# A change to a kernel

A Trainium2 kernel in Tile for eight cores. Each change is traced through the code before it is run; then its result is given, and at the end why.

## The inputs

The reference program's inputs, by name, type and shape, before any split over the cores:

~~~text
x: bfloat16 [32, 512, 512]
adj: bfloat16 [32, 512, 512]
L0_gnn_Wq: bfloat16 [512, 512]
L0_gnn_bq: bfloat16 [512]
L0_gnn_Wk: bfloat16 [512, 512]
L0_gnn_bk: bfloat16 [512]
L0_gnn_Wv: bfloat16 [512, 512]
L0_gnn_bv: bfloat16 [512]
L0_gnn_Wo: bfloat16 [512, 512]
L0_gnn_bo: bfloat16 [512]
L0_gnn_gamma: bfloat16 [512]
L0_gnn_beta: bfloat16 [512]
L1_gnn_fc_w: bfloat16 [512, 512]
L1_gnn_fc_b: bfloat16 [512]
L1_gnn_q_w: bfloat16 [1, 512]
L1_gnn_q_b: bfloat16 [1]
L1_gnn_k_w: bfloat16 [1, 512]
L1_gnn_k_b: bfloat16 [1]
~~~

## The kernel

This version passes the check below.

~~~python
import contextlib
import itertools
import concourse.bass as bass
import concourse.tile as tile
from concourse import mybir
from concourse.libnrt import PhysicalAddress, get_dma_mask_from_physical
from concourse.masks import make_identity
from concourse.replica_groups import logical_to_physical_core_id
F32 = mybir.dt.float32
BF = mybir.dt.bfloat16
AF = mybir.ActivationFunctionType
ALU = mybir.AluOpType
PSUM = bass.MemoryType.PSUM
NB, N, D, H, DK = 4, 512, 512, 8, 64
R_MIN, R_MAX = 1e-18, 1e20
LN_EPS, ADJ_MIN, NEG, SLOPE = 1e-5, 1e-8, 1e9, 0.01
CORE = ("core_a", "core_b", "hbm")
def input_shard_spec():
    return {"x": (CORE, None, None), "adj": (CORE, None, None)}
def kernel(tc, ins, outs):
    nc = tc.nc
    out = outs[0]
    recv = [nc.dram_tensor(f"recv{i}", [7, 128, D], BF) for i in range(4 * NB)]
    with (
        tc.sbuf_pool(name="const", bufs=1) as cp,
        tc.sbuf_pool(name="io", bufs=2) as iop,
        tc.sbuf_pool(name="xtp", bufs=4) as xtp,
        tc.sbuf_pool(name="atr", bufs=3) as atr,
        tc.sbuf_pool(name="l0", bufs=2) as l0,
        tc.sbuf_pool(name="obp", bufs=4) as obp,
        tc.sbuf_pool(name="atp", bufs=3) as atp,
        tc.sbuf_pool(name="xep", bufs=4) as xep,
        tc.sbuf_pool(name="l1", bufs=2) as l1,
        tc.sbuf_pool(name="hp", bufs=1) as hpool,
        tc.sbuf_pool(name="ep", bufs=3) as ep,
        tc.sbuf_pool(name="mm", bufs=2) as mmp,
        tc.sbuf_pool(name="small", bufs=2) as sp,
        tc.tile_pool(name="psqk", bufs=2, space=PSUM) as psqk,
        tc.tile_pool(name="psm", bufs=4, space=PSUM) as psm,
    ):
        nc.scalar.preload_act_table_set("natural_log_exp_and_others")
        pid = nc.sync.partition_id()
        eps = cp.tile([128, 1], F32, name="eps")
        nc.vector.memset(eps[:], LN_EPS)
        warm = cp.tile([128, 512], BF, name="warm")
        nc.vector.memset(warm[:], 0.0)
        wps = psqk.tile([128, 2, 512], F32, name="qk")
        for _ in range(12):
            nc.tensor.matmul(wps[:, 0, :], warm[:, 0:128], warm[:], start=True, stop=True)
        ident = cp.tile([128, 128], BF, name="ident")
        make_identity(nc, ident[:])
        def load_x(b):
            xs = iop.tile([128, 4, D], BF, name="xs")
            nc.sync.dma_start(out=xs[:], in_=ins["x"][b].rearrange("(t p) d -> p t d", p=128))
            return xs
        def load_a(b):
            aj = iop.tile([128, 4, N], BF, name="aj")
            nc.sync.dma_start(out=aj[:], in_=ins["adj"][b].rearrange("(t p) d -> p t d", p=128))
            return aj
        def load_w(name, tag):
            w = l1.tile([128, 4, D], BF, name=tag)
            nc.sync.dma_start(out=w[:], in_=ins[name][:, :].rearrange("(t p) d -> p t d", p=128))
            return w
        def col_bias(src, name):
            t = cp.tile([128, 4], BF, name="cb_" + name)
            nc.sync.dma_start(out=t[:], in_=src.rearrange("(t p) -> p t", p=128))
            return t
        def row_bc(src, name):
            t = cp.tile([128, src.shape[0]], BF, name="rb_" + name)
            nc.sync.dma_start(out=t[:], in_=src.unsqueeze(0).broadcast_to([128, src.shape[0]]))
            return t
        def tr_chunk(pool, src, dst, j2, post=None):
            ps = pool.tile([128, 2, 512], BF, name="ps")
            for jj in range(2):
                for i in range(4):
                    j = 2 * j2 + jj
                    nc.tensor.transpose(ps[:, jj, i * 128:(i + 1) * 128], src[:, i, j * 128:(j + 1) * 128], ident[:])
            o = dst[:, 2 * j2:2 * j2 + 2, :]
            if post is None:
                nc.vector.tensor_copy(o, ps[:])
            else:
                post(o, ps[:], 2 * j2)
        def mm4(ps, lhs, rhs):
            for c in range(4):
                nc.tensor.matmul(ps, lhs(c), rhs(c), start=c == 0, stop=c == 3)
        ones2 = cp.tile([2, 128], BF, name="ones2")
        nc.vector.memset(ones2[:], 1.0)
        link = []
        wT = {}
        C = {}
        B = [dict() for _ in range(NB)]
        def flip_w(key, name):
            wT[key] = l1.tile([128, 4, D], BF, name="A") if key == "f0" else cp.tile([128, 4, D], BF, name="T_" + key)
            nc.sync.dma_start_transpose(out=wT[key][:], in_=ins[name][:, :])
        def flip_x(b):
            B[b]["xT"] = xtp.tile([128, 4, N], BF, name="xT")
            nc.sync.dma_start_transpose(out=B[b]["xT"][:], in_=ins["x"][b])
        def flip_a(b):
            B[b]["ajT"] = atr.tile([128, 4, N], BF, name="ajT")
            nc.sync.dma_start_transpose(out=B[b]["ajT"][:], in_=ins["adj"][b])
        def proj(b, pool, flip=False):
            s = B[b]
            if flip:
                nc.vector.tensor_scalar_max(s["ajT"][:], s["ajT"][:], ADJ_MIN)
            else:
                s["xT"] = xtp.tile([128, 4, N], BF, name="xT")
                for j2 in range(2):
                    tr_chunk(pool, s["xs"], s["xT"], j2)
                    yield
            s["qT"] = l0.tile([128, 4, N], BF, name="qT")
            s["kT"] = l0.tile([128, 4, N], BF, name="kT")
            s["V"] = V = l0.tile([128, 4, H, DK + 1], BF, name="V")
            nc.gpsimd.memset(V[:, :, :, DK:DK + 1], 1.0)
            if not flip:
                s["ajT"] = atr.tile([128, 4, N], BF, name="ajT")
            def qk(o):
                for (w, dst, bias, scale) in (("q", s["qT"], C["bq8"], 0.125), ("k", s["kT"], C["bkf"], 1.0)):
                    ps = pool.tile([128, 512], F32, name="ps")
                    mm4(ps[:], lambda c: wT[w][:, c, o * 128:(o + 1) * 128], lambda c: s["xT"][:, c, :])
                    nc.scalar.activation(dst[:, o, :], ps[:], AF.Identity, bias=bias[:, o:o + 1], scale=scale)
                    yield
            yield from qk(0)
            if not flip:
                for j2 in range(2):
                    tr_chunk(pool, s["aj"], s["ajT"], j2, post=lambda o, i, j: nc.vector.tensor_scalar_max(o, i, ADJ_MIN))
                    yield
            for t in range(4):
                ps = pool.tile([128, 512], F32, name="ps")
                mm4(ps[:], lambda c: s["xT"][:, c, t * 128:(t + 1) * 128], lambda c: wT["v"][:, c, :])
                nc.scalar.copy(V[:, t, :, 0:DK], ps[:].rearrange("p (h d) -> p h d", h=H))
                yield
            for o in range(1, 4):
                yield from qk(o)
        def pv_half(b, hp, e, half):
            s = B[b]
            h = 2 * hp + e
            E = s["E", hp]
            if half == 0:
                s["pv"] = psm.tile([128, 4, DK + 1], F32, name="ps")
                if e == 0:
                    s["O", hp] = l0.tile([128, 4, 128], BF, name="O")
            pv, O, rall = s["pv"], s["O", hp], s["r"]
            for qt in (2 * half, 2 * half + 1):
                for kt in range(4):
                    nc.tensor.matmul(pv[:, qt, :], E[:, kt, e, qt * 128:(qt + 1) * 128], s["V"][:, kt, h, :], start=kt == 0, stop=kt == 3)
            if half == 1:
                with tc.high_priority():
                    nc.vector.reciprocal(rall[:, h, :], pv[:, :, DK])
                    nc.vector.tensor_tensor(O[:, :, e * DK:(e + 1) * DK], pv[:, :, 0:DK],
                                            rall[:, h, :].unsqueeze(2).broadcast_to([128, 4, DK]), ALU.mult)
        def out_tr(b, hp):
            s = B[b]
            if hp == 0:
                s["OT"] = l0.tile([128, 4, N], BF, name="OT")
            ps = psm.tile([128, 512], BF, name="ps")
            for t in range(4):
                nc.tensor.transpose(ps[:, t * 128:(t + 1) * 128], s["O", hp][:, t, :], ident[:])
            nc.vector.tensor_copy(s["OT"][:, hp, :], ps[:])
        def scores(b, hp, kt):
            s = B[b]
            if hp == 0 and kt == 0:
                s["r"] = sp.tile([128, H, 4], F32, name="rall")
            if kt == 0:
                s["E", hp] = ep.tile([128, 4, 2, N], BF, name="E")
            E = s["E", hp]
            ps = psqk.tile([128, 2, 512], F32, name="qk")
            for e in range(2):
                r = slice(64 * e, 64 * e + 64)
                nc.tensor.matmul(ps[:, e, :], s["kT"][r, hp, kt * 128:(kt + 1) * 128], s["qT"][r, hp, :], start=True, stop=True)
            nc.scalar.activation(E[:, kt], ps[:], AF.Exp)
            eng = nc.vector
            eng.tensor_tensor(E[:, kt], E[:, kt], s["ajT"][:, kt, :].unsqueeze(1).broadcast_to([128, 2, N]), ALU.mult)
        def check_sums(b):
            r = B[b]["r"][:].rearrange("p h t -> p (h t)")
            lo = sp.tile([128, 32], F32, name="lo")
            nc.vector.tensor_scalar(lo[:], r, R_MIN, None, ALU.is_ge)
            hi = sp.tile([128, 32], F32, name="hi")
            nc.vector.scalar_tensor_tensor(hi[:], r, R_MAX, lo[:], ALU.is_le, ALU.mult, accum_out=okc[:, b:b + 1])
        def safe_attention(b):
            s = B[b]
            L = hpool.tile([128, 4, N], F32, name="hh")
            nc.vector.tensor_scalar_max(L[:], s["aj"][:], ADJ_MIN)
            nc.scalar.activation(L[:], L[:], AF.Ln)
            s["r"] = sp.tile([128, H, 4], F32, name="rall")
            for hp in range(4):
                s["E", hp] = E = ep.tile([128, 4, 2, N], BF, name="E")
                for e in range(2):
                    r = slice(64 * e, 64 * e + 64)
                    P = l1.tile([128, 4, N], BF, name="A")
                    top = sp.tile([128, 4], F32, name="top")
                    for t in range(4):
                        ps = psqk.tile([128, 2, 512], F32, name="qk")
                        nc.tensor.matmul(ps[:, 0, :], s["qT"][r, hp, t * 128:(t + 1) * 128], s["kT"][r, hp, :], start=True, stop=True)
                        lg = mmp.tile([128, N], F32, name="kq")
                        nc.vector.tensor_tensor_reduce(lg[:], ps[:, 0, :], L[:, t, :], 1.0, -3.0e38, ALU.add, ALU.max, top[:, t:t + 1])
                        nc.vector.tensor_scalar_mul(top[:, t:t + 1], top[:, t:t + 1], -1.0)
                        nc.scalar.activation(P[:, t, :], lg[:], AF.Exp, bias=top[:, t:t + 1])
                    for j2 in range(2):
                        tr_chunk(psm, P, E[:, :, e, :], j2)
                    pv_half(b, hp, e, 0)
                    pv_half(b, hp, e, 1)
                out_tr(b, hp)
        def attention_step(g):
            if g < 16 * NB and g % 2 == 0:
                scores(g // 16, g // 4 % 4, g % 4)
                scores(g // 16, g // 4 % 4, g % 4 + 1)
            if 0 <= g - 5 < 16 * NB:
                u = g - 5
                pv_half(u // 16, u // 4 % 4, u // 2 % 2, u % 2)
            if g >= 20 and (g - 20) % 16 == 1 and g // 16 - 1 < NB:
                check_sums(g // 16 - 1)
            if g >= 10 and (g - 10) % 4 == 0 and (g - 10) // 4 < 4 * NB:
                u = (g - 10) // 4
                out_tr(u // 4, u % 4)
        def route(src, dst):
            a, d = logical_to_physical_core_id(src), logical_to_physical_core_id(dst)
            return get_dma_mask_from_physical(a, d), d
        def send(dst, whole, src, sem):
            cc = link[0]
            for arm in tc.SwitchCoreId([mybir.EngineType.Pool], n=128):
                rank, base = arm.logical % 8, arm.logical - arm.logical % 8
                mask, d = route(arm.logical, base)
                pa = PhysicalAddress.from_phys(d, node_id=arm.node_id_4)
                if rank:
                    cc.remote_dma(dst[rank - 1], src, remote_sem=sem, pid=pa.pnc, routing_id=pa.rid, dma_engine_mask=mask)
                else:
                    inc = sum(bin(route(base + r, base)[0]).count("1") for r in range(1, 8))
                    cc.wait_entry_barrier(synchronizes=[])
                    cc.wait_inc(sem, inc, acquire=whole)
        def residual(b):
            s = B[b]
            s["xe"] = []
            for t in range(4):
                xe = xep.tile([128, D], F32, name="xe")
                nc.gpsimd.tensor_tensor(xe[:], s["xs"][:, t, :], C["boe"][:], ALU.add)
                s["xe"].append(xe)
        def idle_pe(n):
            ps = psm.tile([128, 512], F32, name="ps")
            for _ in range(n):
                nc.tensor.matmul(ps[:], warm[:, 0:128], warm[:], start=True, stop=True)
        def residual_in(b, t):
            s = B[b]
            if t % 2 == 0:
                s.setdefault("hp", []).append(psqk.tile([128, 2, 512], F32, name="qk"))
            h = s["hp"][t // 2][:, t % 2, :]
            nc.tensor.matmul(h, ident[:], s["xs"][:, t, :], start=True, stop=False)
            nc.tensor.matmul(h, ones2[:], C["boe2"][:], start=False, stop=False)
            for c in range(2):
                residual_wo(b, t, c)
        def residual_wo(b, t, c):
            s = B[b]
            h = s["hp"][t // 2][:, t % 2, :]
            nc.tensor.matmul(h, s["OT"][:, c, t * 128:(t + 1) * 128], wT["o"][:, c, :], start=False, stop=c == 3)
        def mask(b):
            s = B[b]
            s["tm"] = []
            for t in range(4):
                tm = xep.tile([128, N], F32, name="tm")
                nc.gpsimd.tensor_scalar(tm[:], s["aj"][:, t, :], -1.0, NEG, ALU.add, ALU.mult)
                s["tm"].append(tm)
        def post_a(b, pool):
            s = B[b]
            last = b + 1 == NB
            mask(b)
            OT = s["OT"]
            qk1 = sp.tile([128, 4, 2], F32, name="qk1")
            def row_logits():
                pl = pool.tile([128, 4, 4], F32, name="ps")
                for t in range(4):
                    for c in range(8):
                        src = OT if c < 4 else s["xT"]
                        nc.tensor.matmul(pl[:, t, :], src[:, c % 4, t * 128:(t + 1) * 128], C["wv"][:, c, :], start=c == 0, stop=c == 7)
                return pl
            def add_logits(pl):
                nc.vector.tensor_tensor(qk1[:], pl[:, :, 0:2], C["hc"][:].unsqueeze(1).broadcast_to([128, 4, 2]), ALU.add)
                nc.vector.tensor_tensor(qk1[:], pl[:, :, 2:4], qk1[:], ALU.add)
            st = sp.tile([128, 4, 6], F32, name="st")
            mv = sp.tile([128, 4, 2], F32, name="mv")
            rstd = sp.tile([128, 4], F32, name="rstd")
            nmr = sp.tile([128, 4], F32, name="nmr")
            s["z"] = z = l1.tile([128, 4, D], BF, name="z")
            s["rs"] = rs = l1.tile([128, 4, D], BF, name="rs")
            def scale_rows(ts):
                nc.scalar.activation(rstd[:, ts], mv[:, ts, 1], AF.Ln, bias=eps[:])
                nc.scalar.activation(rstd[:, ts], rstd[:, ts], AF.Exp, scale=-0.5)
            def normalize(t, h):
                nc.scalar.activation(z[:, t, :], h, AF.Identity, bias=nmr[:, t:t + 1], scale=rstd[:, t:t + 1])
                if not last:
                    shortcut(t)
            s["short"] = set()
            s["shortcut"] = lambda t: shortcut(t)
            def shortcut(t):
                s["short"].add(t)
                nc.gpsimd.tensor_tensor(rs[:, t, :], z[:, t, :], C["gam"][:], ALU.mult)
                nc.gpsimd.tensor_tensor(rs[:, t, :], rs[:, t, :], C["c0"][:], ALU.add)
            def shift_rows(ts):
                nc.vector.scalar_tensor_tensor(nmr[:, ts], mv[:, ts, 0], -1.0, rstd[:, ts], ALU.mult, ALU.mult)
            if last:
                hs = [s["hp"][t // 2][:, t % 2, :] for t in range(4)]
                for t in range(4):
                    residual_wo(b, t, 3)
                pl = row_logits()
                yield
                for t in range(4):
                    nc.vector.bn_stats(st[:, t, :], hs[t])
                    if t == 1:
                        add_logits(pl)
                    if t == 3:
                        for i in range(4):
                            nc.vector.bn_aggr(mv[:, i, :], st[:, i, :])
                    yield
                scale_rows(slice(0, 4))
            else:
                add_logits(row_logits())
                hh = hpool.tile([128, 4, D], F32, name="hh")
                yield
                for t in range(4):
                    ps = pool.tile([128, 512], F32, name="ps")
                    mm4(ps[:], lambda c: OT[:, c, t * 128:(t + 1) * 128], lambda c: wT["o"][:, c, :])
                    nc.vector.tensor_tensor(hh[:, t, :], ps[:], s["xe"][t][:], ALU.add)
                    nc.vector.bn_stats(st[:, t, :], hh[:, t, :])
                    nc.vector.bn_aggr(mv[:, t, :], st[:, t, :])
                    scale_rows(slice(t, t + 1))
                    shift_rows(slice(t, t + 1))
                    normalize(t, hh[:, t, :])
                    yield
            nc.vector.tensor_tensor(qk1[:], qk1[:], rstd[:].unsqueeze(2).broadcast_to([128, 4, 2]), ALU.mult)
            nc.vector.tensor_tensor(qk1[:], qk1[:], C["cst"][:].unsqueeze(1).broadcast_to([128, 4, 2]), ALU.add)
            kh = sp.tile([128, 2, 2, 4], BF, name="kh")
            nc.vector.tensor_copy(kh[:, 0], qk1[:].rearrange("p t v -> p v t"))
            nc.vector.tensor_tensor(kh[:, 1], qk1[:].rearrange("p t v -> p v t"), kh[:, 0], ALU.subtract)
            if last:
                shift_rows(slice(0, 4))
                for t in range(4):
                    normalize(t, hs[t])
            yield
            def key_rows(kb, first):
                for t in range(4):
                    for i in range(2):
                        nc.tensor.matmul(kb[:, t * 128:(t + 1) * 128], kh[:, i, 1, t:t + 1].broadcast_to([128, 128]), ident[:], start=first and i == 0, stop=i == 1 and (first or t == 3))
            if not last:
                kb = pool.tile([128, 512], F32, name="ps")
                key_rows(kb, True)
                kbs = hpool.tile([128, N], F32, name="kbs")
                nc.scalar.copy(kbs[:], kb[:])
            s["A"] = A = l1.tile([128, 4, N], BF, name="A")
            mx = sp.tile([128, 4], F32, name="mx")
            nm = sp.tile([128, 4], F32, name="nm")
            ss = sp.tile([128, 4], F32, name="ss")
            s["rr"] = rr = sp.tile([128, 4], F32, name="rr")
            kqs = {}
            def pair_sum(t):
                if t == 2:
                    kqs["tile"] = psqk.tile([128, 2, 512], F32, name="qk")
                if t < 2:
                    ps = pool.tile([128, 512], F32, name="ps")
                    kqs[t] = ps[:]
                else:
                    kqs[t] = kqs["tile"][:, t - 2, :]
                for i in range(2):
                    nc.tensor.matmul(kqs[t], ident[:], kh[:, i, 0, t:t + 1].broadcast_to([128, 512]), start=i == 0, stop=False)
                key_rows(kqs[t], False)
            def softmax(t):
                if last:
                    kq = kqs[t]
                else:
                    kqt = mmp.tile([128, N], F32, name="kq")
                    kq = kqt[:]
                    nc.scalar.activation(kq, kbs[:], AF.Identity, bias=qk1[:, t, 0:1])
                m = mmp.tile([128, N], F32, name="m")
                nc.vector.tensor_tensor_reduce(m[:], kq, s["tm"][t][:], -1.0, 3.0e38, ALU.add, ALU.min, mx[:, t:t + 1])
                nc.vector.scalar_tensor_tensor(m[:], m[:], SLOPE, m[:], ALU.mult, ALU.min)
                nc.vector.scalar_tensor_tensor(nm[:, t:t + 1], mx[:, t:t + 1], SLOPE, mx[:, t:t + 1], ALU.mult, ALU.min)
                nc.scalar.activation(A[:, t, :], m[:], AF.Exp, bias=nm[:, t:t + 1], scale=-1.0, accum_out=ss[:, t:t + 1])
            def recip(t):
                nc.vector.reciprocal(rr[:, t:t + 1], ss[:, t:t + 1])
            s["softmax"], s["recip"] = softmax, recip
            if last:
                for t in range(4):
                    pair_sum(t)
                    if t == 1:
                        yield
            yield
        def post_b(b, pool):
            s = B[b]
            last = b + 1 == NB
            z, rs, A, rr, sm = s["z"], s["rs"], s["A"], s["rr"], s["softmax"]
            AT, GT = {}, {}
            def tr(t):
                ps = pool.tile([128, 4, 128], BF, name="ps")
                for c in range(4):
                    nc.tensor.transpose(ps[:, c, :], A[:, t, c * 128:(c + 1) * 128], ident[:])
                AT[t] = atp.tile([128, 4, 128], BF, name="AT")
                nc.vector.tensor_copy(AT[t][:], ps[:])
            def gt(t):
                ps = pool.tile([128, 4, 128], F32, name="ps")
                for hc in range(4):
                    mm4(ps[:, hc, :], lambda c: z[:, c, hc * 128:(hc + 1) * 128], lambda c: AT[t][:, c, :])
                GT[t] = atp.tile([128, 4, 128], BF, name="GT")
                with tc.high_priority():
                    nc.scalar.copy(GT[t][:], ps[:])
            def fin(t):
                if t not in s["short"]:
                    s["shortcut"](t)
                s["recip"](t)
                ps = pool.tile([128, 512], F32, name="ps")
                mm4(ps[:], lambda c: GT[t][:, c, :], lambda c: wT["f"][:, c, :])
                ob = obp.tile([128, D], BF, name="ob")
                nc.vector.scalar_tensor_tensor(ob[:], ps[:], rr[:, t:t + 1], rs[:, t, :], ALU.mult, ALU.add)
                sl = slice(t * 128, (t + 1) * 128)
                to = out[NB:, :, :].rearrange("(r b) n d -> r b n d", b=NB)[:, b, sl, :]
                sem = link[0].sems[link[1](b, t)]
                nc_out = lambda o, i: nc.sync.dma_start(out=o, in_=i, cond=pid == 0)
                landing = (link[2] or {}).get((b, t))
                if landing:
                    send([x[:, i, :] for x in landing for i in range(x.shape[1])], [x[:] for x in landing], ob[:], sem)
                else:
                    whole = recv[4 * b + t][:, :, :]
                    send([recv[4 * b + t][r, :, :] for r in range(7)], [whole], ob[:], sem)
                nc_out(out[b, sl, :], ob[:])
                if landing:
                    r0 = 0
                    for x in landing:
                        n = min(x.shape[1], 7 - r0)
                        nc_out(to[r0:r0 + n].rearrange("r n d -> n r d"), x[:, 0:n, :])
                        r0 += n
                else:
                    nc_out(to, whole)
            if b + 1 < NB:
                order = [(sm, 0), (sm, 1), (sm, 2), (sm, 3), (tr, 0), (tr, 1), (gt, 0), (tr, 2), (gt, 1), (fin, 0), (tr, 3), (gt, 2), (fin, 1), (gt, 3), (fin, 2), (fin, 3)]
            else:
                order = [(sm, 0), (sm, 1), (tr, 0), (sm, 2), (gt, 0), (tr, 1), (gt, 1), (sm, 3), (tr, 2), (fin, 0), (tr, 3), (gt, 2), (fin, 1), (gt, 3), (fin, 2), (fin, 3)]
            for f, t in order:
                f(t)
                yield
        def late_prep(pool):
            gcf = cp.tile([128, 4], F32, name="gcf")
            nc.vector.tensor_copy(gcf[:], C["gc"][:])
            wT["f"] = cp.tile([128, 4, D], BF, name="T_f")
            for c in range(4):
                nc.gpsimd.tensor_scalar(wT["f"][:, c, :], wT["f0"][:, c, :], gcf[:, c:c + 1], 0.0, ALU.mult, ALU.add)
            C["ones"] = ones = cp.tile([128, 1], BF, name="ones")
            nc.vector.memset(ones[:], 1.0)
            wgb = l1.tile([128, 2, D], F32, name="rs")
            msum = cp.tile([128, 2], F32, name="msum")
            for i, nm in enumerate(("q", "k")):
                ps = pool.tile([128, 512], F32, name="ps")
                mm4(ps[:], lambda c: C["w1" + nm][:, c:c + 1].broadcast_to([128, 128]), lambda c: C["wfn"][:, c, :])
                nc.vector.scalar_tensor_tensor(wgb[:, i, :], ps[:], 1.0, C["gam"][:], ALU.mult, ALU.mult, accum_out=msum[:, i:i + 1])
                yield
            C["boe"] = boe = cp.tile([128, D], F32, name="boe")
            C["boe2"] = boe2 = cp.tile([2, D], BF, name="boe2")
            ps = pool.tile([128, 512], F32, name="ps")
            mm4(ps[:], lambda c: C["bv"][:, c:c + 1].broadcast_to([128, 128]), lambda c: wT["o"][:, c, :])
            nc.vector.tensor_tensor(boe[:], ps[:], C["bo"][:], ALU.add)
            hl = cp.tile([2, D], BF, name="hl")
            nc.vector.tensor_copy(hl[:], boe[0:2, :])
            nc.vector.tensor_tensor(boe2[:], boe[0:2, :], hl[:], ALU.subtract)
            nc.vector.tensor_copy(boe2[0:1, :], hl[0:1, :])
            yield
            c1 = mmp.tile([128, D], F32, name="m")
            ps = pool.tile([128, 512], F32, name="ps")
            mm4(ps[:], lambda c: C["btc"][:, c:c + 1].broadcast_to([128, 128]), lambda c: wT["f0"][:, c, :])
            nc.vector.tensor_tensor(c1[:], ps[:], C["fcb"][:], ALU.add)
            C["c0"] = c0 = cp.tile([128, D], F32, name="c0")
            nc.gpsimd.tensor_tensor(c0[:], c1[:], C["bet"][:], ALU.add)
            nc.vector.tensor_scalar_mul(msum[:], msum[:], 1.0 / D)
            wgh = l1.tile([128, 2, 2, D], BF, name="A")
            for i in range(2):
                nc.gpsimd.tensor_tensor(wgb[:, i, :], wgb[:, i, :], msum[:, i:i + 1].broadcast_to([128, D]), ALU.subtract)
                nc.gpsimd.tensor_copy(wgh[:, 0, i], wgb[:, i, :])
                nc.gpsimd.tensor_tensor(wgh[:, 1, i], wgb[:, i, :], wgh[:, 0, i], ALU.subtract)
            yield
            yield
            C["wv"] = wv = cp.tile([128, 8, 4], BF, name="wv")
            C["hc"] = hc = cp.tile([128, 2], F32, name="hc")
            C["cst"] = cst = cp.tile([128, 2], F32, name="cst")
            for i, nm in enumerate(("q", "k")):
                junk = mmp.tile([128, D], F32, name="kq")
                nc.vector.scalar_tensor_tensor(junk[:], C["wr" + nm][:], 1.0, c1[:], ALU.mult, ALU.mult, accum_out=cst[:, i:i + 1])
                nc.vector.tensor_tensor(cst[:, i:i + 1], cst[:, i:i + 1], C["b1" + nm][:], ALU.add)
                yield
                junk = mmp.tile([128, D], F32, name="kq")
                nc.vector.scalar_tensor_tensor(junk[:], wgb[:, i, :], 1.0, boe[:], ALU.mult, ALU.mult, accum_out=hc[:, i:i + 1])
                yield
            for _ in range(3):
                yield
            ps = pool.tile([128, 4, 4], F32, name="ps")
            for c in range(4):
                for v in range(4):
                    nc.tensor.matmul(ps[:, c, v:v + 1], wgh[0:1, v // 2, v % 2, c * 128:(c + 1) * 128], ones[0:1, :], start=True, stop=True)
            nc.vector.tensor_copy(wv[:, 4:8, :], ps[:])
            yield
            yield
            yield
            ps = pool.tile([128, 4, 2], F32, name="ps")
            for c in range(4):
                for n in range(8):
                    o, hl = n // 2, n % 2
                    nc.tensor.matmul(ps[:, c, :], C["won"][:, o, c * 128:(c + 1) * 128], wv[:, 4 + o, 2 * hl:2 * hl + 2], start=n == 0, stop=n == 7)
            nc.vector.tensor_copy(wv[:, 0:4, 0:2], ps[:])
            nc.vector.tensor_tensor(wv[:, 0:4, 2:4], ps[:], wv[:, 0:4, 0:2], ALU.subtract)
            yield
        flip_x(0)
        flip_w("q", "L0_gnn_Wq")
        flip_w("k", "L0_gnn_Wk")
        bq = col_bias(ins["L0_gnn_bq"][:], "bq")
        bk = col_bias(ins["L0_gnn_bk"][:], "bk")
        flip_a(0)
        flip_w("v", "L0_gnn_Wv")
        C["bq8"] = cp.tile([128, 4], F32, name="bq8")
        nc.vector.tensor_scalar_mul(C["bq8"][:], bq[:], 0.125)
        C["bkf"] = cp.tile([128, 4], F32, name="bkf")
        nc.vector.tensor_copy(C["bkf"][:], bk[:])
        flip_w("f0", "L1_gnn_fc_w")
        flip_w("o", "L0_gnn_Wo")
        C["wfn"] = load_w("L1_gnn_fc_w", "rs")
        C["bv"] = col_bias(ins["L0_gnn_bv"][:], "bv")
        C["gc"] = col_bias(ins["L0_gnn_gamma"][:], "gc")
        C["btc"] = col_bias(ins["L0_gnn_beta"][:], "btc")
        C["bo"] = row_bc(ins["L0_gnn_bo"][:], "bo")
        C["gam"] = row_bc(ins["L0_gnn_gamma"][:], "gam")
        C["bet"] = row_bc(ins["L0_gnn_beta"][:], "bet")
        C["fcb"] = row_bc(ins["L1_gnn_fc_b"][:], "fcb")
        for nm in ("q", "k"):
            C["w1" + nm] = col_bias(ins[f"L1_gnn_{nm}_w"][0], "w1" + nm)
            C["wr" + nm] = row_bc(ins[f"L1_gnn_{nm}_w"][0], "wr" + nm)
            C["b1" + nm] = row_bc(ins[f"L1_gnn_{nm}_b"][:], "b1" + nm)
        C["won"] = load_w("L0_gnn_Wo", "z")
        def load(b):
            if b < NB:
                B[b]["xs"] = load_x(b)
                B[b]["aj"] = load_a(b)
        def chain(*gens):
            for g in gens:
                yield from g
        group = dict(replica_groups=[list(range(8))], shared_outs=[r[:, :, :] for r in recv])
        okc = cp.tile([128, NB], F32, name="okc")
        flags = cp.tile([128, 8, 16], BF, name="flags")
        mine = cp.tile([128, 16], BF, name="mine")
        with tc.manual_schedule(engines={mybir.EngineType.PE}), contextlib.ExitStack() as stack:
            tok = cp.tile([128, 2], BF, name="tok")
            early = dict(group, shared_outs=[r[:, :, :] for r in recv[:4 * NB - 8]] + [tok[:]])
            pj = proj(0, psm, True)
            next(pj)
            next(pj)
            flip_x(1)
            flip_a(1)
            load(0)
            load(1)
            flip_x(2)
            flip_a(2)
            flip_x(3)
            plan = [[] for _ in range(16 * NB + 6)]
            def place(gen, steps):
                for g in steps:
                    plan[g].append(gen)
            for b in range(NB):
                base = 16 * b
                place(pj, [0, 0, 1, 1, 2, 2, 3, 3, 4, 5] if b == 0 else [base + o for o in (0, 2, 4, 6, 7, 9)])
                if b + 1 < NB:
                    pj = proj(b + 1, psm, True)
                    place(pj, [base + o for o in (7, 9, 11, 12, 14, 15)])
            place(late_prep(psm), [6 + k for k in range(16)])
            pa, pb = {}, {}
            for b in range(NB):
                pa[b], pb[b] = post_a(b, psm), post_b(b, psm)
            for b in range(NB - 2):
                place(chain(pa[b], pb[b]), [16 * b + 23 + r for r in (0, 0, 1, 2, 3, 3, 6, 6, 7, 8, 9, 9, 10, 10, 11, 11, 11, 12, 12, 12, 13, 13, 14)])
            place(pa[NB - 2], [16 * NB - 9 + r for r in (0, 0, 1, 2, 3, 3, 9)])
            place(pb[NB - 2], [16 * NB - 9 + r for r in (9, 9, 10, 10)])
            for g, gens in enumerate(plan):
                attention_step(g)
                for gen in gens:
                    next(gen, None)
                if g == 16:
                    flip_a(3)
                if g == 32:
                    nc.vector.tensor_copy(tok[:, 0:1], B[3]["ajT"][:, 3, N - 1:N])
                    nc.vector.tensor_copy(tok[:, 1:2], B[0]["A"][:, 3, 0:1])
                    cc = stack.enter_context(tc.collective(**early, sems=4 * NB - 8, alternate_barrier_sems=True))
                    link[:] = [cc, lambda b, t: 4 * b + t, None]
                if g in (22, 28, 44):
                    residual((g - 12) // 16)
                if g in (23, 29):
                    B[2 + (g == 29)]["xs"] = load_x(2 + (g == 29))
                if g in (24, 40):
                    B[2 + (g == 40)]["aj"] = load_a(2 + (g == 40))
                for t in {16 * NB + 2: (0,), 16 * NB + 3: (1,), 16 * NB + 4: (2,), 16 * NB + 5: (3,)}.get(g, ()):
                    residual_in(NB - 1, t)
            for t in range(4):
                if t == 2:
                    attention_step(16 * NB + 6)
                residual_wo(NB - 1, t, 2)
            land = {}
            for t in range(4):
                pool, tag = (ep, "E") if t < 3 else (hpool, "hh")
                land[NB - 1, t] = [pool.tile([128, 8, D], BF, name=tag)]
                pool, tags = (l0, ("qT", "kT")) if t < 2 else (atr, ("ajT", "ajT")) if t < 3 else (iop, ("xs", "aj"))
                land[NB - 2, t] = [pool.tile([128, 4, D], BF, name=tag) for tag in tags]
            stack.close()
            late = [x[:] for tiles in land.values() for x in tiles] + [flags[:]]
            cc = stack.enter_context(tc.collective(replica_groups=[list(range(8))], shared_outs=late, sems=9, alternate_barrier_sems=True))
            link[:] = [cc, lambda b, t: 4 * (b - NB + 2) + t, land]
            nc.vector.tensor_scalar(mine[:], okc[:, 0:1].broadcast_to([128, 16]), -1.0, 32.0 * NB, ALU.mult, ALU.add)
            for b in range(1, NB):
                nc.vector.tensor_tensor(mine[:], mine[:], okc[:, b:b + 1].broadcast_to([128, 16]), ALU.subtract)
            inc = cc.remote_dma_broadcast_einops(flags[:], mine[:], remote_sem=cc.sems[8], repeat="R p f -> S p R f")
            cc.wait_inc(cc.sems[8], inc, acquire=[flags[:]])
            bad = cp.tile([128, 1], mybir.dt.int32, name="bad")
            def count_unsafe():
                tot = cp.tile([128, 2], F32, name="tot")
                nc.vector.tensor_reduce(tot[:, 0:1], flags[:].rearrange("p r f -> p (r f)"), mybir.AxisListType.X, ALU.add)
                totb = cp.tile([128, 1], BF, name="totb")
                nc.vector.tensor_copy(totb[:], tot[:, 0:1])
                ps = psm.tile([128, 512], F32, name="ps")
                nc.tensor.matmul(ps[:, 0:1], totb[:].broadcast_to([128, 128]), C["ones"][:], start=True, stop=True)
                nc.vector.tensor_scalar_min(bad[:], ps[:, 0:1], 1.0)
            stack.enter_context(tc.manual_schedule(engines={mybir.EngineType.DVE, mybir.EngineType.Pool}))
            a3, p2, p3 = pa[NB - 1], pb[NB - 2], pb[NB - 1]
            for gen in (p2, a3, a3, a3, p2, p2, a3, a3, p2, p2, a3, p2, p2, 0, p2, a3, p3, p2, 1, p3, a3, p2, p3, p3, p2, 2, p3, p3, p2, p3, p3, 3):
                if isinstance(gen, int):
                    B[NB - 1]["shortcut"](gen)
                else:
                    next(gen)
            assert next(a3, None) is None and next(p2, None) is None
            for _ in p3:
                pass
            count_unsafe()
        unsafe = nc.values_load(bad[0:1, 0:1], min_val=0, max_val=1)
        with tc.If(unsafe > 0):
            with tc.collective(**group, sems=4 * NB, alternate_barrier_sems=True) as cc:
                link[:] = [cc, lambda b, t: 4 * b + t, None]
                for b in range(NB):
                    load(b)
                    for _ in proj(b, psm):
                        pass
                    safe_attention(b)
                    if b + 1 < NB:
                        residual(b)
                    else:
                        B[b]["hp"] = []
                        for t in range(4):
                            residual_in(b, t)
                            residual_wo(b, t, 2)
                    for _ in chain(post_a(b, psm), post_b(b, psm)):
                        pass
~~~

## The check

Each version is built for the chip and then run in the instruction-level simulator with its race detector on. The run must end, and the outputs must be finite and agree with the reference within bounds. A version can fail by a data race, a semaphore race, a deadlock, NaN or inf, wrong values, a read of memory that it has not written, or a refusal by the build. The simulator fills memory that was never written with NaN and refuses most reads of bytes that still belong to an earlier tile. Tile gives a tile its slot at its first write; tiles of one tag take their slots in the order in which the code first writes them, while other ready work may be reordered; a deadlock over slots is found when the kernel is built.

## Change 1, to the kernel above

~~~diff
--- before.py
+++ after.py
@@ -120,6 +120,8 @@
                     nc.scalar.activation(dst[:, o, :], ps[:], AF.Identity, bias=bias[:, o:o + 1], scale=scale)
                     yield
             yield from qk(0)
+            if b == 0:
+                yield from qk(1)
             if not flip:
                 for j2 in range(2):
                     tr_chunk(pool, s["aj"], s["ajT"], j2, post=lambda o, i, j: nc.vector.tensor_scalar_max(o, i, ADJ_MIN))
@@ -129,7 +131,7 @@
                 mm4(ps[:], lambda c: s["xT"][:, c, t * 128:(t + 1) * 128], lambda c: wT["v"][:, c, :])
                 nc.scalar.copy(V[:, t, :, 0:DK], ps[:].rearrange("p (h d) -> p h d", h=H))
                 yield
-            for o in range(1, 4):
+            for o in range(1 + (b == 0), 4):
                 yield from qk(o)
         def pv_half(b, hp, e, half):
             s = B[b]
@@ -557,16 +559,16 @@
                     plan[g].append(gen)
             for b in range(NB):
                 base = 16 * b
-                place(pj, [0, 0, 1, 1, 2, 2, 3, 3, 4, 5] if b == 0 else [base + o for o in (0, 2, 4, 6, 7, 9)])
+                place(pj, [0, 0, 1, 1, 2, 2, 3, 3, 4, 5] if b == 0 else [base + o for o in (0, 1, 2, 5, 8, 9)])
                 if b + 1 < NB:
                     pj = proj(b + 1, psm, True)
-                    place(pj, [base + o for o in (7, 9, 11, 12, 14, 15)])
+                    place(pj, [base + o for o in (10, 11, 12, 13, 14, 15)])
             place(late_prep(psm), [6 + k for k in range(16)])
             pa, pb = {}, {}
             for b in range(NB):
                 pa[b], pb[b] = post_a(b, psm), post_b(b, psm)
             for b in range(NB - 2):
-                place(chain(pa[b], pb[b]), [16 * b + 23 + r for r in (0, 0, 1, 2, 3, 3, 6, 6, 7, 8, 9, 9, 10, 10, 11, 11, 11, 12, 12, 12, 13, 13, 14)])
+                place(chain(pa[b], pb[b]), [16 * b + 23 + r for r in (0, 0, 1, 2, 3, 3, 8, 8, 9, 9, 10, 11, 12, 12, 13, 13, 14, 14, 15, 15, 16, 16, 17)])
             place(pa[NB - 2], [16 * NB - 9 + r for r in (0, 0, 1, 2, 3, 3, 9)])
             place(pb[NB - 2], [16 * NB - 9 + r for r in (9, 9, 10, 10)])
             for g, gens in enumerate(plan):
~~~

### Trace

1. Hunks in the diff's order.
 - `proj`, first hunk: for `b == 0`, `qk(1)` is issued right after `qk(0)`. It uses PSUM tag `ps`, `qT`/`kT` column 1.
 - `proj`, second hunk: the closing loop starts at `1 + (b == 0)`.
 - Placement of `pj`: block offsets for b>0 become (0,1,2,5,8,9), and the next batch's become (10..15).
 - Placement of `chain(pa[b], pb[b])` for b = 0 and 1: new offsets from 16b+23. Tags touched include `A`, `z`, `rs`, `tm`, `AT`, `GT`, `ob` and the early collective's semaphores.

2. Does `proj` keep its yield count? For b=0 it has 2 + 2 + 4 + 2·2 = 12, and for b>0 it has 2 + 4 + 3·2 = 12. Two `next` calls plus ten placements consume b=0, and six plus six consume the others. All q, k and V columns are issued; `range(2, 4)` omits only the column already done.

3. Are q, k and V ready when `scores` and `pv_half` read them? `attention_step(g)` runs before the generators of the same g.
 - b=0: qk(1) at g=0, V0 and V1 at 1, V2 and V3 at 2, qk(2) at 3, qk(3) at 4 and 5. The reads are hp=1 at g=4, V at g=5, hp=2 at 8 and hp=3 at 12. All come later.
 - b=1: qk(0) and V take g=10..15. Then q1 at 16, k1 at 17, q2 at 18, k2 at 21, q3 at 24, k3 at 25. The reads are hp=1 at 20, hp=2 at 24 and hp=3 at 28. The tightest is k2 at 21 against 24, which closes.

4. Do the l0 slots (bufs=2) collide? `proj(2)` first writes at g=26 and takes batch 0's `qT`, `kT` and `V`. The last `scores` of batch 0 is at g=14, and its last `pv_half` is at g=63−48+5=20. The later start only widens the margin.

5. Chain yields. `post_a` (not last) yields 7 times: one after `hh`, four for t, one after `kh`, one at the end. `post_b` yields 16 times, so the total is 23, and the new list has 23 entries. Call k=8..11 the softmax steps sm0..sm3, k=17 fin0 and k=23 fin3.
 - Old offsets: k=7 and 8 at 6, sm1 at 7, sm2 at 8, sm3 at 9. For b=0, sm3 falls at g=32.
 - New offsets: k=7 and 8 at 8, sm1 and sm2 at 9, sm3 at 10. For b=0, sm0 falls at g=31, sm1 and sm2 at 32, sm3 at 33.

6. What else is pinned to a g in this region? At `if g == 32:`, after that g's generators, stands `nc.vector.tensor_copy(tok[:, 1:2], B[0]["A"][:, 3, 0:1])`. Row block 3 of `A` is written only by `softmax(3)`, through `nc.scalar.activation(A[:, t, :], ...)`. In the old order sm3 ran among the generators of g=32, just before this copy. In the new order it runs at g=33, after it.

7. Could another writer fill `A[:, 3, 0:1]` first? `s["A"]` is created at k=7 (g=31), so the key exists and Python raises no KeyError. By g=32 only t=0, 1 and 2 are written. Could the scheduler place sm3 ahead of the copy? The copy is traced first, so the later write is a write-after-read and is held behind it.

8. What lies in those bytes? Tag `A` in `l1` has two slots. First writes come in the order `wT["f0"]`, `wgh`, then batch 0's `A`, which takes `f0`'s slot at sm0. Each is 4·512·2 = 4096 bytes per partition. `f0` filled block 3 by a transposing DMA, but this tile has not, so the copy reads bytes not yet written by this tile. The check refuses that, although `tok` only serves ordering. `B[3]["ajT"]` is loaded at g=16, so the other half of `tok` is sound.

9. Remaining places. fin0 of b=0 is at g=37, after `link` is set at 32. fin3 of b=1 is at 39+17=56, below the plan's 70 entries, with semaphore index 7 of 8. Batch 1's `tm` starts at g=39, after batch 0's sm3 at 33. Batch 2's `z` is written at g=55 or later, after batch 0's gt3 at 39. `mask(1)` reads `aj` at g=39, before `load_a(3)` at 40. In the fallback, `proj(0)` issues each column once.

10. Weighing: the projection shifts hold with margins of at least three steps. The softmax delay moves the write of `A[:, 3, :]` behind a fixed read at g=32, certain on every schedule since the read precedes the write in the code. The forecast is a refused read of bytes not yet written by this tile.

Verdict before the run: it reads memory that it has not written, or goes out of bounds (chance of passing: 4 in 100).

### Result

The version read memory that it had not written, or went out of bounds.

~~~text
concourse.bass_interp.WorkerFailure: Worker process crashed during simulation: 1 (exit code 1), 2 (exit code 1), 3 (exit code 1), 4 (exit code 1), 5 (exit code 1), 6 (exit code 1), 7 (exit code 1), 8 (exit code 1)
Worker 1 raised RuntimeError: Attempt to read data for sbuf tensor A_1177 (id: 123) accessed memory that's uninitialized
(The other workers' errors are in this exception's `raised`, and on stderr.)
~~~

## Trying a fix

Steps 6 to 8 found it: `A_1177` in worker 1's RuntimeError is likely batch 0's `A`, whose block 3 the `tok` copy at g=32 reads before sm3 at g=33. The repair can put token and collective behind sm3; moving that block to g=33 keeps the new placements.

~~~diff
--- before.py
+++ after.py
@@ -578,5 +578,5 @@
                 if g == 16:
                     flip_a(3)
-                if g == 32:
+                if g == 33:
                     nc.vector.tensor_copy(tok[:, 0:1], B[3]["ajT"][:, 3, N - 1:N])
                     nc.vector.tensor_copy(tok[:, 1:2], B[0]["A"][:, 3, 0:1])
~~~

At g=33 the generators run first, so `softmax(3)` has written `A[:, 3, :]` before the copy is traced. `link` is set four steps before fin0 at g=37, and all eight early semaphores stay in use. The new risk is a fault hidden behind the crash: the delayed softmax and moved projections had not run to the end. Slots and reads by later batches keep their order, and the build already accepted the slots, so a pass is likely. Chance of passing: 90 in 100.

The patched version passed the check.

The run confirms that with the block at g=33 the whole change passes the check; the patched version was not run on a chip. The patch moves only the two `tok` copies and the entry of the early collective, so the pass bears out that the refused read was the copy from block 3 of batch 0's `A`. The patch cures the fault and keeps every new placement. It gives up one step of lead: the early collective is entered at g=33, four steps ahead of `fin(0)` instead of five. Reading block 2 of `A` at g=32, already written by `softmax(2)`, is another place to mend, not run.

## Why change 1 failed

The rule is the check's: with few exceptions memory must be written before it is read; and Tile orders a write traced after a read of the same bytes behind it. Before the change, `softmax(3)` ran among the generators of g = 32, just ahead of the copy pinned to the end of that step. Nothing but that coincidence of steps protected the read.

On a chip the printed code sends the stale value only into `tok`, which serves as one of the `shared_outs` and reaches no output, so only the checker objects (not run).

The trace in hindsight. Steps 5 and 6 decided it. Step 7 rightly ruled out an earlier writer.

Step 3 is inexact in "The tightest is k2 at 21 against 24": k1 at 17 against 20 and k3 at 25 against 28 have the same margin of three. Its conclusion stands.

Step 8 guessed in "takes `f0`'s slot": `wgh`, the other earlier tile of this tag, is also finished by g = 31, so the code does not fix which slot `A` takes. The fault does not depend on it.

The pass of the patched version fits the projection shifts and the late start of `proj(2)` being sound in the simulator, since it keeps them.

To carry over. When a change moves generator steps in a placement plan, check each statement pinned to a fixed step, such as `if g == 32:`, for reads of what the moved steps write.
